# A change to a kernel

A Trainium2 kernel in raw Bass. Each change is traced through the code before it is run; then its result is given, and at the end why.

## The inputs

From the reference program:

~~~python
kernel_name = 'mk_perceiver_d1_seqx_r2_171e0f'
~~~

The reference program's inputs, by name, type and shape:

~~~text
x: float32 [16, 64, 512]
ctx_1024: float32 [16, 1601, 512]
L0_xattn_Wq: float32 [512, 512]
L0_xattn_Wk: float32 [512, 512]
L0_xattn_Wv: float32 [512, 512]
L0_xattn_Wp: float32 [512, 512]
L0_xattn_bp: float32 [512]
L0_attn_Wq: float32 [512, 512]
L0_attn_bq: float32 [512]
L0_attn_Wk: float32 [512, 512]
L0_attn_bk: float32 [512]
L0_attn_Wv: float32 [512, 512]
L0_attn_bv: float32 [512]
L0_attn_Wo: float32 [512, 512]
L0_attn_bo: float32 [512]
L0_ffn_W_fc: float32 [2048, 512]
L0_ffn_W_proj: float32 [512, 2048]
~~~

## The kernel

This version passes the check below. Parts that the changes do not touch are left out, as marked.

~~~python
import numpy as np
import concourse.bass as bass
from concourse import mybir
from contextlib import ExitStack
F32 = mybir.dt.float32
F32R = mybir.dt.float32r
ALU = mybir.AluOpType
ACT = mybir.ActivationFunctionType
AX = mybir.AxisListType
B, N, M, D = 16, 64, 1601, 512
H, DH = 16, 32
FF = 2048
P = 128
DC = D // P
MP = M + M % 2
TOK = B * N
TT = TOK // P
JT = -(-M // P)
# ... lines 19 to 21 left out
KC = -(-MP // KW)
KWL = MP - (KC - 1) * KW
NBLK = H * DH // P
HB = P // DH
HQ = HB * N
# ... lines 27 to 41 left out
SQ = 32
ROW_N = 9
LAST_SUM = 7
PIECES = ((0, 4), (4, 8), (8, JT))
SUMS = JT - 1
LAST_V = (3, 6, 9, VT - 1)
AHEAD_OUT = 4
ROWS_AHEAD, BIASED = 3, 5
# ... lines 50 to 58 left out
    at = place(unit) - RING
    if at in (KEYS, -1):
# ... lines 61 to 66 left out
        mem, spikes = 0.0, 0
# ... lines 68 to 81 left out
def three_passes(pe, out, left, right):
    for c in range(DC):
        for n, (a, b) in enumerate(((0, 0), (1, 0), (0, 1))):
            mm = pe.matmul(out, left(a, c), right(b, c),
                           start=(c == 0 and n == 0), stop=(c == DC - 1 and n == 2))
    return mm
def reached(eng, sem, count):
    if isinstance(count, int) and count <= 0:
        return
    eng.wait_ge(sem, count)
# ... lines 92 to 96 left out
class Context:
    def __init__(self, nc, ctx):
        self.raw = ctx.enter_context(nc.sbuf_tensor("y_raw", [P, DC * MP], F32))
        self.parts = ctx.enter_context(nc.sbuf_tensor("y_parts", [P, 2, DC, MP], F32R))
        self.keep = ctx.enter_context(nc.sbuf_tensor("w_keep", [P, 2, DC, D], F32R))
        raw = self.raw
        parts = self.parts[:].rearrange("p s c m -> p s (c m)")
        self.rows = raw[:, 0:DC * TOK]
# ... lines 105 to 112 left out
        at = BY_QUARTER[t // TILES] + t % TILES * P
        return self.parts[:, s, c, at:at + P]
    def quarter(self, q):
        at, w = kchunk(q)
        return self.raw[:, DC * at:DC * (at + w)].rearrange("p (c m) -> p c m", c=DC)
    def part(self, s, q):
        at, w = kchunk(q)
        return self.parts[:, s, :, at:at + w]
class Shared:
    def __init__(self, nc, ctx, context):
        sb = lambda n, s, d=F32: ctx.enter_context(nc.sbuf_tensor(n, s, d))
        sem = lambda n: ctx.enter_context(nc.semaphore(n))
# ... lines 125 to 128 left out
        self.context = context
# ... lines 130 to 133 left out
def prologue(nc, x, yT, wq, wk, q_dram, sh, ident, ones, s_ps):
    ctx = ExitStack()
    with ctx:
        sb = lambda n, s, d=F32: ctx.enter_context(nc.sbuf_tensor(n, s, d))
        sem = lambda n: ctx.enter_context(nc.semaphore(n))
        HALF = TT // 2
# ... lines 140 to 145 left out
        xnT = sb("p_xnT", [P, 2, DC, TOK], F32R)
# ... lines 147 to 151 left out
        t_ps = [ctx.enter_context(nc.psum_tensor(f"p_t{i}", [P, 512], F32)) for i in range(4)]
# ... lines 153 to 162 left out
        def _(sp):
            def rows(n):
# ... lines 165 to 175 left out
            for n in range(NQ - 1):
                half, i = half_of(n)
# ... lines 178 to 188 left out
        def _(dve):
            def norm(half):
                tiles = range(half * HALF, (half + 1) * HALF)
                at = slice(half * HALF, (half + 1) * HALF)
                step = half * (2 * HALF + 5)
# ... lines 194 to 273 left out
        def _(pe):
            def turn(half):
                for t in range(half * HALF, (half + 1) * HALF):
# ... lines 277 to 279 left out
                    for c in range(DC):
                        mm = pe.transpose(t_ps[t % 4][:, c * P:(c + 1) * P], xs[:, t, c * P:(c + 1) * P], ident[:])
                    mm.then_inc(turned, 1)
            def product(n, c, a, b, start=False, stop=False):
                half, i = half_of(n)
                return pe.matmul(q_bank[n % 4], wq_s[:, a, c, i * P:(i + 1) * P],
                                 xnT[:, b, c, half * HT:(half + 1) * HT], start=start, stop=stop)
            def first_queries(units):
# ... lines 288 to 297 left out
                for n in units:
                    for c in range(DC):
                        mm = product(n, c, 0, 1, stop=(c == DC - 1))
                    mm.then_inc(sh.q_ps, 1)
            def queries(units):
                for n in units:
                    half, i = half_of(n)
# ... lines 305 to 316 left out
def cross_attention(nc, x, yT, y_left, v_left, q_dram, o_dram, wv, wp, bp, awq, sh, ident, ones, s_ps):
    ctx = ExitStack()
    with ctx:
        sb = lambda n, s, d=F32: ctx.enter_context(nc.sbuf_tensor(n, s, d))
        sem = lambda n: ctx.enter_context(nc.semaphore(n))
# ... lines 322 to 325 left out
        with ExitStack() as first:
            first.enter_context(nc.sbuf_tensor("first_blocks", [P, NBLK - 1, JT, HQ], F32))
# ... lines 328 to 355 left out
        def bank(unit):
# ... lines 357 to 369 left out
        def stored(q):
# ... lines 371 to 378 left out
        def _(sp):
            def load(batch, q):
# ... lines 381 to 435 left out
        def _(pool):
            def totals(b, i, tiles=JT):
                done, at = len(PIECES) * (NBLK * b + i), SUMS * (NBLK * b + i)
                acc = fold[:, i, :]
# ... lines 440 to 455 left out
            for t in range(BIASED):
                if t == ROWS_AHEAD:
                    pool.wait_ge(x_late, 16)
                rows = y.w_raw if t < ROWS_AHEAD else x_rows
                pool.tensor_tensor(rows[:, t, :], rows[:, t, :], y.w_raw[:, ROWS_AHEAD, :], ALU.add)
        @block.scalar
        def _(act):
            def key(b, i, c):
# ... lines 464 to 466 left out
                unit = KC * i + c
# ... lines 468 to 602 left out
        def _(dve):
# ... lines 604 to 611 left out
            def wide(i):
# ... lines 613 to 631 left out
            def row_of_peaks(b, i):
                block = NBLK * b + i
                step = ROW_N * block
                first = slice(0, SQ)
# ... lines 636 to 655 left out
            def subtract(b, i):
# ... lines 657 to 743 left out
        def _(pe):
# ... lines 745 to 749 left out
            def keys(b, i, c):
                at, w = kchunk(c)
                unit = KC * i + c
# ... lines 753 to 772 left out
            def scores(b, i, h):
# ... lines 774 to 779 left out
                for t in range(a, z):
                    for g in range(HB):
                        rows = slice(g * DH, (g + 1) * DH)
                        for side in range(2):
                            at = t * P + side * N
                            mm = pe.matmul(s_ps[side * N:(side + 1) * N, g, (t - a) * N:(t - a + 1) * N],
# ... lines 786 to 789 left out
            def weigh(b, i, at=small_ps, summed=JT):
# ... lines 791 to 801 left out
                for g in range(HB):
                    mm = pe.matmul(at[g * DH:(g + 1) * DH, N:2 * N], ones[:, 0:DH], fold[:, i, g * N:(g + 1) * N],
                                   start=True, stop=(summed == JT))
                for t in range(summed, JT):
                    m = jtile(t)
                    for g in range(HB):
                        mm = pe.matmul(at[g * DH:(g + 1) * DH, N:2 * N], ones[0:m, 0:DH],
                                       prob[0:m, i, t, g * N:(g + 1) * N], start=False, stop=(t == JT - 1))
                mm.then_inc(pv_ok, 1)
# ... lines 811 to 889 left out
class OutputAndNorm:
    HALF = TT // 2
    def __init__(self, nc, ctx, tag, x, xnT, rows, ident, product, turn, there=0, biased_rows=None):
        sb = lambda n, s, d=F32: ctx.enter_context(nc.sbuf_tensor(f"{tag}_{n}", s, d))
        sem = lambda n: ctx.enter_context(nc.semaphore(f"{tag}_{n}"))
        self.x, self.xnT, self.ident = x, xnT, ident
# ... lines 896 to 898 left out
        self.biased, self.added, self.step, self.var_ok, self.root_ok = (
            sem("biased"), sem("added"), sem("step"), sem("var"), sem("root"))
        self.xn_ok, self.full, self.turned, self.hi_ok, self.lo_ok = (
            sem("xn_ok"), sem("full"), sem("turned"), sem("hi_ok"), sem("lo_ok"))
# ... lines 903 to 906 left out
    def pe_turn(self, pe, tiles):
        for t in tiles:
            pe.wait_ge(self.xn_ok, t + 1)
            if t >= 4:
                pe.wait_ge(self.lo_ok, t - 3)
            for c in range(DC):
                mm = pe.transpose(self.turn[t][:, c * P:(c + 1) * P], self.xn[:, t, c * P:(c + 1) * P],
                                  self.ident[:])
            mm.then_inc(self.turned, 1)
    def act_root(self, act, half):
        at = slice(half * self.HALF, (half + 1) * self.HALF)
        act.wait_ge(self.var_ok, half + 1)
        act.activation(self.ve[:, 1, at], self.ve[:, 0, at], ACT.Sqrt).then_inc(self.root_ok, 1)
    def act_high(self, act, tiles):
        for t in tiles:
            act.wait_ge(self.turned, t + 1)
            act.activation(self.xnT[:, 0, :, t * P:(t + 1) * P],
                           self.turn[t].rearrange("p (c q) -> p c q", c=DC), ACT.Copy).then_inc(self.hi_ok, 1)
    def dve_low(self, dve, tiles):
        for t in tiles:
            dve.wait_ge(self.hi_ok, t + 1)
            dve.tensor_tensor(self.xnT[:, 1, :, t * P:(t + 1) * P],
                              self.turn[t].rearrange("p (c q) -> p c q", c=DC),
                              self.xnT[:, 0, :, t * P:(t + 1) * P].bitcast(F32), ALU.subtract).then_inc(self.lo_ok, 1)
    def dve_add(self, dve, tiles):
        x = self.x
        for t in tiles:
# ... lines 934 to 936 left out
            else:
                reached(dve, self.biased, t + 1 - BIASED)
                row = self.biased_rows[:, t, :] if t < ROWS_AHEAD else self.xn[:, t, :]
            reached(dve, self.full, t + 1 - self.there)
            dve.tensor_tensor(x[:, t, :], self.product[t], row, ALU.add).then_inc(self.added, 1)
            dve.wait_ge(self.added, t + 1)
            dve.bn_stats(self.stats[:, t, :], x[:, t, :]).then_inc(self.step, 1)
            self.n += 1
    def dve_norm(self, dve, half):
        mv, ve, step = self.mv, self.ve, self.step
        tiles = range(half * self.HALF, (half + 1) * self.HALF)
        at = slice(half * self.HALF, (half + 1) * self.HALF)
        dve.wait_ge(step, self.n)
        for t in tiles:
            dve.bn_aggr(mv[:, t, :], self.stats[:, t, :]).then_inc(step, 1)
            self.n += 1
        dve.wait_ge(step, self.n)
        dve.tensor_scalar_add(ve[:, 0, at], mv[:, at, 1], EPS).then_inc(self.var_ok, 1)
        dve.wait_ge(self.root_ok, half + 1)
        dve.reciprocal(ve[:, 2, at], ve[:, 1, at]).then_inc(step, 1)
        self.n += 1
        for out, a, b in ((3, 2, 2), (4, 3, 0)):
            dve.wait_ge(step, self.n)
            dve.tensor_tensor(ve[:, out, at], ve[:, a, at], ve[:, b, at], ALU.mult).then_inc(step, 1)
            self.n += 1
        dve.wait_ge(step, self.n)
        dve.tensor_scalar(ve[:, 3, at], ve[:, 4, at], -0.5, 1.5, ALU.mult, ALU.add).then_inc(step, 1)
        self.n += 1
        dve.wait_ge(step, self.n)
        dve.tensor_tensor(ve[:, 4, at], ve[:, 2, at], ve[:, 3, at], ALU.mult).then_inc(step, 1)
        self.n += 1
        dve.wait_ge(step, self.n)
        for t in tiles:
            dve.tensor_scalar(self.xn[:, t, :], self.x[:, t, :], mv[:, t, 0:1], ve[:, 4, t:t + 1],
                              ALU.subtract, ALU.mult).then_inc(self.xn_ok, 1)
def attention_and_feed_forward(nc, x, attn_w, attn_b, wo, bo, alibi, w_ffn, context, x_sb, xnT, ident, out, s_ps):
# ... lines 973 to 992 stand in the diff
        sb = lambda n, s, d=F32: ctx.enter_context(nc.sbuf_tensor(n, s, d))
        sem = lambda n: ctx.enter_context(nc.semaphore(n))
        bv_sb, b_col = sb("bv_sb", [P, D]), sb("b_col", [P, 2, NBLK])
        small = sb("sa_small", [P, CHAIN, 3, H])
        t_bank = ctx.enter_context(nc.psum_tensor("t_bank", [P, 512], F32))[:]
        o_banks = ctx.enter_context(nc.psum_tensor("o_banks", [P, 2, 512], F32))
        ring = ctx.enter_context(nc.psum_tensor("ring_bank", [P, 512], F32))[:]
        wide = [s_ps[:, n, :] for n in range(4)]
        o_bank = [o_banks[:, n, :] for n in range(2)]
        o_ps = o_banks[:, :, 0:4 * N].rearrange("p a (b i q) -> p a b i q", b=2, i=2)
        co = OutputAndNorm(nc, ctx, "co", x_sb, xnT, context.rows, ident, wide + [ring] + wide[1:], [t_bank] + o_bank + wide[:1] + [t_bank] + o_bank + [ring], AHEAD_OUT,
                           context.w_raw)
        so = OutputAndNorm(nc, ctx, "so", x_sb, xnT, context.rows, ident,
                           [ring] * HALF + [t_bank, ring, t_bank, o_bank[0]], wide + wide)
        with ExitStack() as attn:
            sa = lambda n, s, d=F32: attn.enter_context(nc.sbuf_tensor(n, s, d))
            qT, kT = sa("qT", [P, NBLK, TOK]), sa("kT", [P, NBLK, TOK])
            al_sb = sa("al_sb", [P, 4, 4 * N])
            w_qk = sa("aw_raw", [P, 2, DC, D])
# ... lines 1012 to 1018 stand in the diff
        v_sb = context.rows.rearrange("p (t d) -> p t d", t=TT)
        v_sw = w_qk[:].rearrange("p a c e -> p (a c) e")
# ... lines 1021 to 1029 stand in the diff
                                                        sem("v_full"), sem("v_out"))
        wo_in, wo_hi, wo_lo, al_in = sem("wo_in"), sem("wo_hi"), sem("wo_lo"), sem("al_in")
        sw_in = [sem(f"sa_sw_in{n}") for n in range(TT // 2)]
        s_full, s_out, max_ok, sub_ok, exp_ok = sem("sa_s_full"), sem("sa_s_out"), sem("sa_max"), sem("sa_sub"), sem("sa_exp")
        sum_ok, rec_ok, pr_ok = sem("sa_sum"), sem("sa_rec"), sem("sa_pr")
        turned, pT_ok, pv_ok, o_hi, o_lo = (sem("sa_turned"), sem("sa_pT"), sem("sa_pv"), sem("sa_o_hi"), sem("sa_o_lo"))
# ... lines 1036 to 1044 stand in the diff
        def turn_bank(t, n):
            bank = t_bank if t < 5 else wide[2 * ((t - 5) % 2) + n]
            return bank.rearrange("p (j b q) -> p j b q", j=4, b=2)
        def qk_unit(u):
            return u // 8, u // 4 % 2, u % 4
        def qk_bank(u):
# ... lines 1051 to 1077 stand in the diff
                at = slice(2 * pair, 2 * pair + 2)
                sp.wait_ge(v_out, 2 * pair + 2)
                sp.dma_start(v_sw[0:N, at, :], v_sb[N:P, at, :]).then_inc(sw_in[pair], 16)
                sp.dma_start(v_sw[N:P, at, :], v_sb[0:N, at, :]).then_inc(sw_in[pair], 16)
            sp.dma_start(bo_row, bo.rearrange("(a d) -> a d", a=1).broadcast_to((P, D))).then_inc(bo_in, 16)
            sp.dma_start(w_raw[1], attn_w[1].rearrange("(c p) e -> p c e", p=P)).then_inc(aw_in[1], 16)
            for n, b in enumerate(attn_b[:2]):
                sp.dma_start(b_col[:, n, :], b).then_inc(b_in, 16)
            sp.dma_start(bv_sb[:], attn_b[2].rearrange("(a d) -> a d", a=1).broadcast_to((P, D))).then_inc(bv_in, 16)
            sp.dma_start(al_sb[:].rearrange("p g k -> p (g k)"), alibi.broadcast_to((P, H * N))).then_inc(al_in, 16)
            sp.wait_ge(co.biased, TT - BIASED)
            sp.wait_ge(co.added, ROWS_AHEAD)
            sp.dma_start(w_raw[2], attn_w[2].rearrange("(c p) e -> p c e", p=P)).then_inc(aw_in[2], 16)
            sp.wait_ge(aw_lo, 2)
            sp.dma_start(context.w_raw, wo.rearrange("(c p) e -> p c e", p=P)).then_inc(wo_in, 16)
# ... lines 1093 to 1102 stand in the diff
            sp.wait_ge(stored, 16 * TT)
        @block.gpsimd
        def _(pool):
            def subtract(t):
                k = t % CHAIN
                pool.wait_ge(max_ok, t + 1)
                pool.tensor_tensor(sc[:, k], sc[:, k], small[:, k, 0, :].unsqueeze(2).broadcast_to((P, H, N)),
                                   ALU.subtract).then_inc(sub_ok, 1)
            def divide(t):
                k = t % CHAIN
                pool.wait_ge(rec_ok, t + 1)
                pool.tensor_tensor(sc[:, k], sc[:, k], small[:, k, 2, :].unsqueeze(2).broadcast_to((P, H, N)),
                                   ALU.mult).then_inc(pr_ok, 1)
            for t in range(BIASED, TT):
                pool.tensor_tensor(co.xn[:, t, :], co.xn[:, t, :], bp_row, ALU.add).then_inc(co.biased, 1)
            pool.wait_ge(bo_in, 16)
            for t in range(TT):
                pool.wait_ge(co.xn_ok, t + 1)
                pool.tensor_tensor(x_sb[:, t, :], x_sb[:, t, :], bo_row, ALU.add).then_inc(so.biased, 1)
            subtract(0)
            subtract(1)
            divide(0)
            subtract(2)
            divide(1)
            divide(2)
            subtract(3)
            divide(3)
            subtract(4)
            subtract(5)
            divide(4)
            divide(5)
            subtract(6)
# ... lines 1135 to 1144 stand in the diff
                act.wait_ge(aw_in[n], 16)
                act.activation(w_s[n][:, 0], w_raw[n], ACT.Copy).then_inc(aw_hi, 1)
            def qk(u):
                half, n, i = qk_unit(u)
                act.wait_ge(qk_full, u + 1)
                act.activation((qT, kT)[n][:, i, half * 512:(half + 1) * 512], qk_bank(u), ACT.Identity,
# ... lines 1151 to 1154 left out
            def copy(t, n):
                if n == 0:
                    reached(act, pv_ok, t - 1)
                act.wait_ge(turned, 2 * t + n + 1)
                act.activation(pT[:, t % 2, 4 * n:4 * n + 4], turn_bank(t, n), ACT.Copy).then_inc(pT_ok, 1)
            def high(t):
                act.wait_ge(pv_ok, t + 1)
                for a in range(2):
# ... lines 1163 to 1179 stand in the diff
            act.wait_ge(co.full, TT - AHEAD_OUT)
            attention_weights(1)
            act.wait_ge(b_in, 32)
            for u in range(4):
                qk(u)
            co.act_high(act, range(HALF, TT))
# ... lines 1186 to 1189 left out
            act.activation(context.keep[:, 0], context.w_raw, ACT.Copy).then_inc(wo_hi, 1)
# ... lines 1191 to 1228 left out
            weights(0)
            high(6)
            weights(1)
            copy(7, 0)
            copy(7, 1)
            so.act_root(act, 0)
            high(7)
            weights(2)
            so.act_high(act, range(HALF))
            so.act_root(act, 1)
            for n in range(ALL + 1):
# ... lines 1240 to 1263 stand in the diff
                dve.wait_ge(aw_hi, n)
                dve.tensor_tensor(w_s[n][:, 1], w_raw[n], w_s[n][:, 0].bitcast(F32), ALU.subtract).then_inc(aw_lo, 1)
            def value(t):
                dve.wait_ge(v_full, t + 1)
                dve.tensor_tensor(v_sb[:, t, :], v_bank(t), bv_sb[:], ALU.add).then_inc(v_out, 1)
            def soft(t):
# ... lines 1270 to 1273 left out
                elif t == CHAIN - 1:
                    dve.wait_ge(so.biased, TT)
                dve.scalar_tensor_tensor(sc[:, k].rearrange("p (g i) n -> p g (i n)", g=4), s_ps[:, :, 0:4 * N],
                                         SCALE, al_sb[:], ALU.mult, ALU.add).then_inc(s_out, 1)
                dve.wait_ge(s_out, t + 1)
                dve.tensor_reduce(small[:, k, 0, :], sc[:, k], AX.X, ALU.max).then_inc(max_ok, 1)
            def normal(t):
                k = t % CHAIN
                dve.wait_ge(exp_ok, t + 1)
                dve.tensor_reduce(small[:, k, 1, :], sc[:, k], AX.X, ALU.add).then_inc(sum_ok, 1)
                dve.wait_ge(sum_ok, t + 1)
                dve.reciprocal(small[:, k, 2, :], small[:, k, 1, :]).then_inc(rec_ok, 1)
            def low(t):
                dve.wait_ge(o_hi, t + 1)
                for a in range(2):
# ... lines 1289 to 1326 stand in the diff
            co.dve_add(dve, range(HALF, TT))
            co.dve_norm(dve, 1)
            attention_weights(1)
            co.dve_low(dve, range(HALF, TT))
# ... lines 1331 to 1338 left out
            dve.tensor_tensor(context.keep[:, 1], context.w_raw, context.keep[:, 0].bitcast(F32),
                              ALU.subtract).then_inc(wo_lo, 1)
# ... lines 1341 to 1363 left out
            so.dve_add(dve, range(0, 1))
            low(4)
            so.dve_add(dve, range(1, 2))
            normal(7)
            low(5)
            so.dve_add(dve, range(2, 3))
            low(6)
            so.dve_add(dve, range(3, 4))
            so.dve_norm(dve, 0)
            so.dve_add(dve, range(4, 5))
            low(7)
            so.dve_add(dve, range(5, 6))
# ... lines 1376 to 1430 stand in the diff
                for t in tiles:
                    if t > AHEAD_OUT:
                        pe.wait_ge(co.added, t - AHEAD_OUT + 1)
                    co.pe_product(pe, t, context.attended, context.keep)
            def qk(u):
                half, n, i = qk_unit(u)
                reached(pe, aw_lo, n)
                pe.wait_ge(co.lo_ok, HALF * (half + 1))
                if u == 0:
                    pass
                elif u < 4:
                    pe.wait_ge(co.added, HALF + u + 1)
                elif u < 8:
                    pe.wait_ge(qk_out, u - 3)
                elif u < 10:
                    pe.wait_ge(v_out, u - 7)
                elif u > 10:
# ... lines 1448 to 1450 left out
                three_passes(pe, qk_bank(u), lambda a, c: w_s[n][:, a, c, i * P:(i + 1) * P],
                             lambda a, c: xnT[:, a, c, half * 512:(half + 1) * 512]).then_inc(qk_full, 1)
            def value(t):
                pe.wait_ge(aw_lo, 2)
                if t < 2:
                    pe.wait_ge(co.lo_ok, TT)
                elif t == 2:
# ... lines 1458 to 1460 left out
                three_passes(pe, v_bank(t), lambda a, c: xnT[:, a, c, t * P:(t + 1) * P],
                             lambda a, c: w_s[2][:, a, c, :]).then_inc(v_full, 1)
            def scores(t):
                if t % HALF == 0:
                    pe.wait_ge(qk_out, 8 * (t // HALF + 1))
                reached(pe, s_out, t)
                for i in range(4):
                    for g in range(4):
                        rows = slice(g * DH, (g + 1) * DH)
                        for b in range(2):
                            at = slice(t * P + b * N, t * P + (b + 1) * N)
                            mm = pe.matmul(s_ps[b * N:(b + 1) * N, g, i * N:(i + 1) * N], qT[rows, i, at],
                                           kT[rows, i, at], start=True, stop=True)
                mm.then_inc(s_full, 1)
            def transposes(t, n):
# ... lines 1476 to 1481 left out
                elif t < 7:
# ... lines 1483 to 1485 left out
                bank = turn_bank(t, n)
                for j in range(4):
                    mm = pe.transpose(bank[:, j].rearrange("p b q -> p (b q)"),
                                      sc[:, t % CHAIN, 2 * (4 * n + j):2 * (4 * n + j + 1)].rearrange(
                                          "p h n -> p (h n)"), ident[:])
                mm.then_inc(turned, 1)
            def weigh(t):
# ... lines 1493 to 1495 left out
                reached(pe, o_lo, t)
                for pair in range(2):
                    for b in range(2):
                        for a in range(2):
                            rows, i = slice(a * N, (a + 1) * N), 2 * pair + a
                            for g in range(4):
                                v = v_sb if a == b else v_sw
                                mm = pe.matmul(o_ps[g * DH:(g + 1) * DH, a, b, pair, :],
                                               v[rows, t, (4 * i + g) * DH:(4 * i + g + 1) * DH],
                                               pT[rows, t % 2, 2 * g + pair, b, :], start=True, stop=True)
                mm.then_inc(pv_ok, 1)
            def self_out(t):
# ... lines 1508 to 1511 left out
                elif t < 4:
                    pe.wait_ge(so.added, t)
                elif t == 4:
                    pe.wait_ge(pT_ok, 10)
                elif t < 7:
# ... lines 1517 to 1552 stand in the diff
            for u in range(4):
                qk(u)
            co.pe_turn(pe, range(HALF, TT))
# ... lines 1556 to 1608 left out
            self_out(4)
            weigh(7)
            self_out(5)
# ... lines 1612 to 1628 stand in the diff
    with ctx:
        sb = lambda n, s, d=F32: ctx.enter_context(nc.sbuf_tensor(n, s, d))
        ident, ones = sb("ident", [P, P]), sb("ones", [P, P])
        context = Context(nc, ctx)
        s_ps = ctx.enter_context(nc.psum_tensor("s_ps", [P, HB, 512], F32))
        with ExitStack() as first:
            sh = Shared(nc, first, context)
            prologue(nc, x, yT, xwq, xwk, q_dram, sh, ident, ones, s_ps)
            cross_attention(nc, x, yT, y_left, v_left, q_dram, o_dram, xwv, xwp, xbp, awq, sh, ident, ones, s_ps)
        x_sb = sb("x_sb", [P, TT, D])
        xnT = sb("xnT", [P, 2, DC, TOK], F32R)
        attention_and_feed_forward(nc, x, (awq, awk, awv), (abq, abk, abv), awo, abo, alibi, w_ffn, context, x_sb,
                                   xnT, ident, out, s_ps)
def kernel(x, ctx_1024, L0_xattn_Wq, L0_xattn_Wk, L0_xattn_Wv, L0_xattn_Wp, L0_xattn_bp, L0_attn_Wq, L0_attn_bq,
# ... lines 1643 to 1645 left out
    y = np.zeros((B, D, MP), np.float32)
# ... lines 1647 to 1652 left out
    fc = np.asarray(L0_ffn_W_fc).reshape(FF // P, P, DC, P).transpose(0, 3, 2, 1).reshape(FF // P, P, D)
    proj = np.asarray(L0_ffn_W_proj).T.reshape(FF // P, P, D)
# ... lines 1655 to 1661 left out
    arrays = {
        "x": np.asarray(x).reshape(TOK, D), "yT": np.concatenate(quarters, axis=2), "y_left": left,
# ... lines 1664 to 1680 left out
~~~

## The check

Each version is built for the chip and then run in the instruction-level simulator with its race detector on. The run must end, and the outputs must be finite and agree with the reference within bounds. A version can fail by a data race, a semaphore race, a deadlock, NaN or inf, wrong values, a read of memory that it has not written, or a refusal by the build. The simulator fills memory that was never written with NaN and refuses most reads of bytes that still belong to an earlier tile.

## Change 1, to the kernel above

~~~diff
--- before.py
+++ after.py
@@ -973,20 +973,23 @@
     CHAIN = 3
     FB = FF // P
     STEPS, BETA = 5, 0.9
-    GROUPS = [range(0, 4), range(4, 6), range(6, 8)]
-    LAST_TILES = GROUPS[-1]
-    BANKS = [(0, 1, 2, 3), (0, 1), (2, 3)]
-    ALL = len(GROUPS) * FB
     LEVELS = spike_levels(STEPS, BETA)
     OPS = STEPS + 1
-    PER_BLOCK = 2
-    RAW, WIDE, OWN, HELD, AS, HS, HB = 3, 6, 5, 13, 2, 3, 4
-    MISSING = FB - HELD
-    LOADS = FB + MISSING * (len(GROUPS) - 1)
-    LEAD = 3
+    RAW, WS, PS, AS, HS, HB = 3, 4, 9, 2, 3, 4
+    AGAIN = FB - PS
+    LOADS = FB + AGAIN
+    EARLY_UNITS = [(0, 0), (1, 0), (2, 0), (3, 0), (0, 1), (1, 1), (2, 1), (3, 1)]
+    HIDDEN = EARLY_UNITS + [(f, half) for f in range(WS, FB) for half in range(2)]
+    UNIT = {unit: n for n, unit in enumerate(HIDDEN)}
+    ALL = len(HIDDEN)
+    KEPT = FB - HS
+    SPLIT_LATE = [UNIT[f, 1] for f in range(KEPT, FB)]
+    SPLITS = [n for n in range(ALL) if n not in SPLIT_LATE] + SPLIT_LATE
+    LATE_ORDER = [*range(AGAIN, FB), *range(AGAIN)]
+    LAST_W = D // 2
     HALF = OutputAndNorm.HALF
-    AHEAD, LAG = 3, 3
-    EARLY = 1
+    EARLY, LEAD = 1, 3
+    OWN = 10
     QK = 2 * NBLK * 2
     ctx = ExitStack()
     with ctx:
@@ -1012,7 +1015,7 @@
             sc = sa("sa_chain", [P, CHAIN, H, N])
         f_raw = sb("f_raw", [P, RAW, 2 * D])
         h_s = sb("f_h", [P, HS, 2, 512], F32R)
-        w_own = sb("f_w", [P, OWN, 2, 2 * D], F32R)
+        h_own = sb("f_h_late", [P, OWN, 2, D], F32R)
         bias_rows = sc[:, CHAIN - 1].rearrange("p h n -> p (h n)")
         bp_row, bo_row = context.w_raw[:, ROWS_AHEAD, :], bias_rows[:, D:2 * D]
         w_raw, w_s = [w_qk[:, 0], w_qk[:, 1], context.w_raw], context.w_side
@@ -1021,9 +1024,12 @@
         pT = context.w_raw.rearrange("p c e -> p (c e)").rearrange("p (k j b n) -> p k j b n", k=2, j=H // 2, b=2)
         att = xnT
         relu, sq = context.w_raw[:, 0:2], context.w_raw[:, 2:4]
-        y_sb = context.rows.rearrange("p (t d) -> p t d", t=TT)
-        acc = y_sb[:, len(GROUPS[0]):]
+        rows = context.rows.rearrange("p (s w) -> p s w", w=D)
+        acc = rows[:, TT - 1, :]
+        wide_slots = context.parts[:].rearrange("p s c m -> p s (c m)")
+        keep_slots = context.keep[:].rearrange("p s c e -> p s (c e)")
         y_ps, h_ps = wide, [o_bank[1], ring, t_bank, o_bank[0]]
+        late_ps, rest_ps = h_ps, wide[0]
         bo_in, b_in, bv_in = sem("bo_in"), sem("b_in"), sem("bv_in")
         aw_in = {n: sem(f"aw_in{n}") for n in (1, 2)}
         aw_hi, aw_lo, qk_full, qk_out, v_full, v_out = (sem("aw_hi"), sem("aw_lo"), sem("qk_full"), sem("qk_out"),
@@ -1036,9 +1042,8 @@
         w_in = [sem(f"f_w_in{n}") for n in range(RAW)]
         w_hi, w_lo, h_full, relu_ok, sq_ok, h_hi, h_lo = (sem("f_w_hi"), sem("f_w_lo"), sem("f_h_full"), sem("f_relu"),
                                                           sem("f_sq"), sem("f_h_hi"), sem("f_h_lo"))
-        y_part, y_out, spike, done, stored = (sem("f_y_part"), sem("f_y_out"), sem("f_spike"), sem("f_done"),
-                                              sem("f_stored"))
-        last_first, y_tile = sem("f_last_first"), sem("f_y_tile")
+        y_part, y_done, spike, done, stored = (sem("f_y_part"), sem("f_y_done"), sem("f_spike"), sem("f_done"),
+                                               sem("f_stored"))
         block = ctx.enter_context(nc.Block())
         def att_tile(a, c, t):
             return att[:, a, c, t * P:(t + 1) * P]
@@ -1051,27 +1056,31 @@
             return wide[u % 4] if u < 8 else t_bank if u == 9 else ring
         def v_bank(t):
             return t_bank if t == 1 else ring
-        def load_of(n):
-            return n % FB + MISSING * (n // FB)
-        def last_use(load):
-            return load - HELD + (FB - MISSING) * ((load - HELD) // MISSING)
-        def place_of(load):
-            slot = load % HELD
-            if slot < WIDE:
-                return context.parts[:].rearrange("p s c m -> p s (c m)")[:, :, slot * 2 * D:(slot + 1) * 2 * D]
-            if slot < WIDE + OWN:
-                return w_own[:, slot - WIDE]
-            at = (slot - WIDE - OWN) * 2 * D
-            return context.keep[:].rearrange("p s c e -> p s (c e)")[:, :, at:at + 2 * D]
-        def tokens(n):
-            tiles = GROUPS[n // FB]
-            return slice(tiles[0] * P, (tiles[-1] + 1) * P), len(tiles) * P
-        def h_place(n):
-            w = tokens(n)[1]
-            at = w * (n // HS % 2) if n // FB == len(GROUPS) - 1 else 0
-            return h_s[:, n % HS, :, at:at + w]
-        def h_before(n):
-            return n - HS if n < ALL - FB + HS else n - 2 * HS
+        def wide_slot(n):
+            return wide_slots[:, :, n * D:(n + 1) * D]
+        def hidden_weights(f):
+            return wide_slot(2 * (f % WS))
+        def out_weights(f):
+            n = f % PS
+            if n <= WS:
+                return wide_slot(2 * n + (n < WS))
+            return keep_slots[:, :, (n - WS - 1) * D:(n - WS) * D]
+        def weights_again(f):
+            return xnT.rearrange("p s c t -> p s (c t)")[:, :, f * D:(f + 1) * D]
+        def h_place(f, half):
+            if half == 0 or f >= KEPT:
+                return h_s[:, f % HS]
+            if f < OWN:
+                return h_own[:, f]
+            return wide_slot(f - OWN + 2 * WS + 1)
+        def squares(n):
+            return rows[:, SPLIT_LATE.index(n), :] if n in SPLIT_LATE else sq[:, n % AS]
+        def parts_of(n):
+            return SPLITS.index(n) + 1
+        def both(f):
+            return f < WS
+        def split_of(f, second):
+            return 2 * f + 1 + (second or both(f))
         @block.sync
         def _(sp):
             def swapped(pair):
@@ -1093,10 +1102,17 @@
             for pair in range(TT // 2):
                 swapped(pair)
             sp.wait_ge(s_full, TT)
-            for n in range(LOADS):
-                if n >= RAW:
-                    sp.wait_ge(w_lo, n - RAW + 1)
-                sp.dma_start(f_raw[:, n % RAW, :], w_ffn[n % FB]).then_inc(w_in[n % RAW], 16)
+            def room(n):
+                if n >= FB + RAW:
+                    sp.wait_ge(w_lo, 2 * FB + n - FB - RAW + 1)
+                elif n >= RAW:
+                    sp.wait_ge(w_lo, split_of(n - RAW, True))
+            for n in range(FB):
+                room(n)
+                sp.dma_start(f_raw[:, n % RAW, :], w_ffn[n]).then_inc(w_in[n % RAW], 16)
+            for n in range(FB, LOADS):
+                room(n)
+                sp.dma_start(f_raw[:, n % RAW, 0:D], w_ffn[n - FB][:, D:2 * D]).then_inc(w_in[n % RAW], 16)
             for t in range(TT):
                 sp.wait_ge(done, t + 1)
                 sp.dma_start(out[t * P:(t + 1) * P, :], x_sb[:, t, :]).then_inc(stored, 16)
@@ -1135,10 +1151,17 @@
             divide(6)
             subtract(7)
             divide(7)
-            for n in range(LOADS):
-                w = place_of(n)
-                pool.wait_ge(w_hi, n + 1)
-                pool.tensor_tensor(w[:, 1], f_raw[:, n % RAW, :], w[:, 0].bitcast(F32), ALU.subtract).then_inc(w_lo, 1)
+            def weights_low(w, n, at, count, step):
+                pool.wait_ge(w_hi, count)
+                pool.tensor_tensor(w[:, 1], f_raw[:, n % RAW, at], w[:, 0].bitcast(F32), ALU.subtract).then_inc(w_lo, step)
+            for f in range(FB):
+                if both(f):
+                    weights_low(wide_slots[:, :, 2 * f * D:2 * (f + 1) * D], f, slice(0, 2 * D), split_of(f, True), 2)
+                else:
+                    weights_low(hidden_weights(f), f, slice(0, D), split_of(f, False), 1)
+                    weights_low(out_weights(f), f, slice(D, 2 * D), split_of(f, True), 1)
+            for f in range(AGAIN):
+                weights_low(weights_again(f), FB + f, slice(0, D), 2 * FB + f + 1, 1)
         @block.scalar
         def _(act):
             def attention_weights(n):
@@ -1163,17 +1186,28 @@
                     dst = att[:, 0, a::2, t * P:(t + 1) * P].rearrange("p i (b q) -> p b i q", b=2)
                     ins = act.activation(dst, o_ps[:, a], ACT.Copy)
                 ins.then_inc(o_hi, 1)
-            def weights(n):
-                w = place_of(n)
+            def weights_high(w, n, at, step):
                 act.wait_ge(w_in[n % RAW], 16 * (n // RAW + 1))
-                if n >= HELD:
-                    act.wait_ge(y_part, last_use(n) + 1)
-                act.activation(w[:, 0], f_raw[:, n % RAW, :], ACT.Copy).then_inc(w_hi, 1)
+                act.activation(w[:, 0], f_raw[:, n % RAW, at], ACT.Copy).then_inc(w_hi, step)
+            def weights(f):
+                if both(f):
+                    weights_high(wide_slots[:, :, 2 * f * D:2 * (f + 1) * D], f, slice(0, 2 * D), 2)
+                    return
+                act.wait_ge(h_full, UNIT[f - WS, 1] + 1)
+                weights_high(hidden_weights(f), f, slice(0, D), 1)
+                if f >= PS:
+                    act.wait_ge(y_part, f - PS + 1)
+                weights_high(out_weights(f), f, slice(D, 2 * D), 1)
             def hidden_high(n):
-                w = tokens(n)[1]
+                f, half = HIDDEN[n]
                 act.wait_ge(sq_ok, n + 1)
-                reached(act, y_part, h_before(n) + 1)
-                act.activation(h_place(n)[:, 0], sq[:, n % AS, 0:w], ACT.Copy).then_inc(h_hi, 1)
+                if n == SPLIT_LATE[-1]:
+                    act.wait_ge(y_done, HALF)
+                elif n in SPLIT_LATE:
+                    act.wait_ge(y_part, f + 1)
+                elif half == 0 and f >= HS:
+                    act.wait_ge(y_part, f - HS + 1)
+                act.activation(h_place(f, half)[:, 0], squares(n), ACT.Copy).then_inc(h_hi, 1)
             co.act_root(act, 0)
             co.act_high(act, range(HALF))
             co.act_root(act, 1)
@@ -1240,24 +1274,24 @@
                 if n == EARLY:
                     so.act_high(act, range(HALF, TT))
                 if n < ALL:
-                    w = tokens(n)[1]
                     act.wait_ge(h_full, n + 1)
                     if n >= AS:
                         act.wait_ge(sq_ok, n - AS + 1)
-                    act.activation(relu[:, n % AS, 0:w], h_ps[n % HB][:, 0:w], ACT.Relu).then_inc(relu_ok, 1)
-                if n >= 1:
+                    act.activation(relu[:, n % AS], h_ps[n % HB], ACT.Relu).then_inc(relu_ok, 1)
+                if n >= 1 and n - 1 not in SPLIT_LATE:
                     hidden_high(n - 1)
-                if n == FB + AHEAD - 1:
-                    for t, k in zip(GROUPS[0], BANKS[0]):
-                        if t == GROUPS[0][-1]:
-                            act.wait_ge(y_part, FB)
-                        else:
-                            act.wait_ge(y_tile, t + 1)
-                        act.activation(y_sb[:, t, :], y_ps[k], ACT.Copy).then_inc(y_out, 1)
-                if n + LEAD < FB:
-                    weights(n + LEAD)
-                elif n < ALL and n >= FB and n % FB in range(FB // 2, FB // 2 + MISSING):
-                    weights(FB + MISSING * (n // FB - 1) + n % FB - FB // 2)
+                if n == 0:
+                    weights(WS - 1)
+                elif n < ALL and HIDDEN[n][1] == 1:
+                    f = HIDDEN[n][0]
+                    if f < LEAD:
+                        weights(f + WS)
+                    elif f + LEAD < FB and f > LEAD:
+                        weights(f + LEAD)
+            for f in range(AGAIN):
+                if f < HS:
+                    hidden_high(SPLIT_LATE[f])
+                weights_high(weights_again(f), FB + f, slice(0, D), 1)
         @block.vector
         def _(dve):
             def attention_weights(n):
@@ -1289,38 +1323,36 @@
                     dst = att[:, :, a::2, t * P:(t + 1) * P].rearrange("p s i (b q) -> p s b i q", b=2)
                     ins = dve.tensor_tensor(dst[:, 1], o_ps[:, a], dst[:, 0].bitcast(F32), ALU.subtract)
                 ins.then_inc(o_lo, 1)
-            def neuron(t, k, y, total):
-                if k == 0:
-                    return dve.tensor_scalar(total, y, LEVELS[0], None, ALU.is_gt)
-                if k == STEPS:
-                    return dve.scalar_tensor_tensor(x_sb[:, t, :], total, 1.0 / STEPS, x_sb[:, t, :],
-                                                    ALU.mult, ALU.add)
-                return dve.scalar_tensor_tensor(total, y, LEVELS[k], total, ALU.is_gt, ALU.add)
-            def spikes(q):
-                t, k = q // OPS, q % OPS
-                if q:
-                    dve.wait_ge(spike, q)
-                if k == 0 and t < len(GROUPS[0]):
-                    dve.wait_ge(y_out, t + 1)
-                if k == 0 and t == GROUPS[1][0]:
-                    dve.wait_ge(y_part, 2 * FB)
-                y = y_sb[:, t, :] if t < len(GROUPS[0]) else y_ps[BANKS[1][t - GROUPS[1][0]]]
-                neuron(t, k, y, acc[:, 0, :]).then_inc(spike, 1)
-                if k == OPS - 1:
-                    dve.wait_ge(spike, q + 1)
-                    dve.sem_inc(done, 1)
+            def spikes(t, sums, at=slice(0, D), bank=None):
+                for k in range(OPS):
+                    if k == 0:
+                        dve.wait_ge(y_done, sums)
+                    if count[0]:
+                        dve.wait_ge(spike, count[0])
+                    y = (y_ps + late_ps)[t] if bank is None else bank
+                    if k == 0:
+                        mm = dve.tensor_scalar(acc[:, at], y[:, at], LEVELS[0], None, ALU.is_gt)
+                    elif k == STEPS:
+                        mm = dve.scalar_tensor_tensor(x_sb[:, t, at], acc[:, at], 1.0 / STEPS, x_sb[:, t, at],
+                                                      ALU.mult, ALU.add)
+                    else:
+                        mm = dve.scalar_tensor_tensor(acc[:, at], y[:, at], LEVELS[k], acc[:, at], ALU.is_gt, ALU.add)
+                    mm.then_inc(spike, 1)
+                    count[0] += 1
+            def finished():
+                dve.wait_ge(spike, count[0])
+                dve.sem_inc(done, 1)
+            count = [0]
             def square(n):
-                w = tokens(n)[1]
                 dve.wait_ge(relu_ok, n + 1)
-                if n >= AS:
-                    dve.wait_ge(h_lo, n - AS + 1)
-                dve.scalar_tensor_tensor(sq[:, n % AS, 0:w], h_ps[n % HB][:, 0:w], 0.0, relu[:, n % AS, 0:w],
+                if n >= AS and n not in SPLIT_LATE:
+                    dve.wait_ge(h_lo, parts_of(n - AS))
+                dve.scalar_tensor_tensor(squares(n), h_ps[n % HB], 0.0, relu[:, n % AS],
                                          ALU.max, ALU.mult).then_inc(sq_ok, 1)
             def hidden_low(n):
-                w = tokens(n)[1]
-                dve.wait_ge(h_hi, n + 1)
-                dve.tensor_tensor(h_place(n)[:, 1], sq[:, n % AS, 0:w], h_place(n)[:, 0].bitcast(F32),
-                                  ALU.subtract).then_inc(h_lo, 1)
+                place = h_place(*HIDDEN[n])
+                dve.wait_ge(h_hi, parts_of(n))
+                dve.tensor_tensor(place[:, 1], squares(n), place[:, 0].bitcast(F32), ALU.subtract).then_inc(h_lo, 1)
             co.dve_add(dve, range(HALF))
             co.dve_norm(dve, 0)
             co.dve_low(dve, range(HALF))
@@ -1376,55 +1408,21 @@
             so.dve_low(dve, range(HALF))
             so.dve_add(dve, range(6, TT))
             so.dve_norm(dve, 1)
-            q = 0
             for n in range(ALL + 1):
-                end = q
-                if n < ALL and n % FB >= AHEAD:
-                    end = max(q, min(q + PER_BLOCK, OPS * GROUPS[n // FB][0]))
                 if n == EARLY:
                     so.dve_low(dve, range(HALF, TT))
                 if n < ALL:
                     square(n)
-                if q < end:
-                    spikes(q)
-                    q += 1
-                if n >= 1:
+                if n >= 1 and n - 1 not in SPLIT_LATE:
                     hidden_low(n - 1)
-                for q in range(q, end):
-                    spikes(q)
-                q = max(q, end)
-            for q in range(q, OPS * LAST_TILES[0]):
-                spikes(q)
-            first = OPS * LAST_TILES[0]
-            op = [0, 0]
-            sent = [0]
-            def last(j):
-                k = op[j]
-                if k == 0:
-                    dve.wait_ge(*((last_first, 1), (y_part, ALL))[j])
-                else:
-                    dve.wait_ge(spike, first + before[j] + 1)
-                neuron(LAST_TILES[j], k, y_ps[BANKS[-1][j]], acc[:, 1 + j, :]).then_inc(spike, 1)
-                before[j] = sent[0]
-                sent[0] += 1
-                op[j] += 1
-            before = [0, 0]
-            last(0)
-            last(0)
-            last(0)
-            last(0)
-            last(1)
-            last(0)
-            last(1)
-            last(0)
-            last(1)
-            dve.wait_ge(spike, first + before[0] + 1)
-            dve.sem_inc(done, 1)
-            last(1)
-            last(1)
-            last(1)
-            dve.wait_ge(spike, first + before[1] + 1)
-            dve.sem_inc(done, 1)
+            for n in SPLIT_LATE:
+                hidden_low(n)
+            for t in range(TT - 1):
+                spikes(t, t + 1)
+                finished()
+            spikes(TT - 1, TT, slice(0, LAST_W))
+            spikes(TT - 1, TT + 1, slice(LAST_W, D), rest_ps)
+            finished()
         @block.tensor
         def _(pe):
             def cross_out(tiles):
@@ -1517,36 +1515,45 @@
                     pe.wait_ge(so.added, t - 1)
                 so.pe_product(pe, t, att_tile, context.keep)
             def hidden(n):
-                at, w = tokens(n)
-                pe.wait_ge(w_lo, load_of(n) + 1)
+                f, half = HIDDEN[n]
+                at = slice(half * HALF * P, (half + 1) * HALF * P)
+                pe.wait_ge(w_lo, split_of(f, False))
                 if n >= HB:
                     pe.wait_ge(sq_ok, n - HB + 1)
                 elif n >= 1:
                     pe.wait_ge(so.added, TT - HB + n + 1)
-                if n == 0 or n == FB:
-                    pe.wait_ge(so.lo_ok, TT if n else HALF)
-                fc = place_of(load_of(n)).rearrange("p s (m c f) -> p s m c f", m=2, c=DC)
-                three_passes(pe, h_ps[n % HB][:, 0:w], lambda a, c: fc[:, a, 0, c, :],
+                if f == 0:
+                    pe.wait_ge(so.lo_ok, HALF * (half + 1))
+                fc = hidden_weights(f).rearrange("p s (c f) -> p s c f", c=DC)
+                three_passes(pe, h_ps[n % HB], lambda a, c: fc[:, a, c, :],
                              lambda a, c: xnT[:, a, c, at]).then_inc(h_full, 1)
-            def project(n, banks):
-                group, f = n // FB, n % FB
-                pe.wait_ge(h_lo, n + 1)
-                if n == 0:
+            def project(f):
+                pe.wait_ge(h_lo, parts_of(UNIT[f, 0]))
+                pe.wait_ge(w_lo, split_of(f, True))
+                if f == 0:
                     pe.wait_ge(so.lo_ok, TT)
-                if f == 0 and group:
-                    pe.wait_ge(y_out, banks[-1] + 1)
-                for bank in banks:
-                    k = BANKS[group].index(bank)
+                for k in range(HALF):
                     for m, (a, b) in enumerate(((0, 0), (1, 0), (0, 1))):
-                        mm = pe.matmul(y_ps[bank], h_place(n)[:, a, k * P:(k + 1) * P],
-                                       place_of(load_of(n))[:, b, D:2 * D],
+                        mm = pe.matmul(y_ps[k], h_place(f, 0)[:, a, k * P:(k + 1) * P], out_weights(f)[:, b, :],
                                        start=(f == 0 and m == 0), stop=(f == FB - 1 and m == 2))
-                    if bank == BANKS[group][-1]:
+                    if f == FB - 1:
+                        mm.then_inc(y_done, 1)
+                    elif k == HALF - 1:
                         mm.then_inc(y_part, 1)
-                    elif n == FB - 1:
-                        mm.then_inc(y_tile, 1)
-                    elif n == ALL - 1:
-                        mm.then_inc(last_first, 1)
+            def project_late(t, bank, at=slice(0, D)):
+                k = t - HALF
+                for n, f in enumerate(LATE_ORDER):
+                    if t == HALF and n == 0:
+                        pe.wait_ge(h_lo, ALL - len(SPLIT_LATE))
+                    if t == HALF and f >= KEPT:
+                        pe.wait_ge(h_lo, parts_of(UNIT[f, 1]))
+                    if t == HALF and f < AGAIN:
+                        pe.wait_ge(w_lo, 2 * FB + f + 1)
+                    w = weights_again(f) if f < AGAIN else out_weights(f)
+                    for m, (a, b) in enumerate(((0, 0), (1, 0), (0, 1))):
+                        mm = pe.matmul(bank[:, at], h_place(f, 1)[:, a, k * P:(k + 1) * P], w[:, b, at],
+                                       start=(n == 0 and m == 0), stop=(n == FB - 1 and m == 2))
+                mm.then_inc(y_done, 1)
             cross_out(range(AHEAD_OUT, TT - 1))
             co.pe_turn(pe, range(HALF))
             cross_out(range(TT - 1, TT))
@@ -1612,17 +1619,21 @@
             so.pe_turn(pe, range(HALF))
             self_out(6)
             self_out(7)
-            for n in range(ALL + AHEAD + LAG):
-                if n < ALL:
-                    hidden(n)
+            for n in range(ALL):
+                hidden(n)
                 if n == EARLY:
                     so.pe_turn(pe, range(HALF, TT))
-                if AHEAD <= n < ALL - FB + AHEAD:
-                    project(n - AHEAD, BANKS[(n - AHEAD) // FB])
-                elif ALL - FB + AHEAD <= n < ALL + AHEAD:
-                    project(n - AHEAD, BANKS[-1][:1])
-                if n >= ALL - FB + AHEAD + LAG:
-                    project(n - AHEAD - LAG, BANKS[-1][1:])
+                f, half = HIDDEN[n]
+                if half == 1 and f < LEAD:
+                    project(f)
+                elif half == 1 and f > LEAD:
+                    project(f - 1)
+            project(FB - 1)
+            for t in range(HALF, TT - 1):
+                project_late(t, late_ps[t - HALF])
+            project_late(TT - 1, late_ps[-1], slice(0, LAST_W))
+            pe.wait_ge(done, 1)
+            project_late(TT - 1, rest_ps, slice(LAST_W, D))
 def perceiver(nc, x, yT, y_left, xwq, xwk, xwv, xwp, xbp, awq, abq, awk, abk, awv, abv, awo, abo, w_ffn, alibi,
               out, v_left, q_dram, o_dram):
     ctx = ExitStack()
~~~

### Trace

1. Hunks. Constants: FB=16, HALF=4, TT=8, WS=4, PS=9, AGAIN=7, LOADS=23, ALL=32, KEPT=13, OWN=10, HS=3, HB=4, AS=2, LAST_W=256. UNIT[f,half]=8+2(f-4)+half for f>=4; SPLIT_LATE=[27,29,31]; LATE_ORDER=[7..15,0..6].
- `w_own` becomes `h_own` [P,10,2,512].
- `rows`, `acc`=rows[:,7], `wide_slots`, `keep_slots`, `late_ps`=h_ps, `rest_ps`=wide[0].
- `y_out`, `last_first`, `y_tile` go; `y_done` comes.
- New placement helpers.
- SP: `room`, 16 full and 7 half loads.
- Pool: `weights_low`, steps 2 or 1.
- ACT: `weights_high`, `weights`, `hidden_high`; main loop and tail.
- DVE: `spikes`, `square`, `hidden_low`; main loop and tail.
- PE: `hidden`, `project`, `project_late`; main loop and tail.

2. Space. `w_own` held 5·2·1024·4 = 40960 bytes; `h_own` holds 10·2·512·4 = 40960. No growth. `wide_slots` has DC·MP = 6408 columns, so 12 slots of 512 (6144). hidden_weights: slots 0,2,4,6. out_weights n=0..3: slots 1,3,5,7; n=4: slot 8; n=5..8: keep columns 0..2048. h_place(f,1) for f=10,11,12: slots 9,10,11. All disjoint and in range. weights_again(f): xnT columns f·512, up to 3584 of 4096.

3. Order of `weights` on ACT. Before the loop 0,1,2; n=0: 3; n=4,5,6: 4,5,6; n=7 (f=3): none; n=9 (f=4): 7; ... n=25 (f=12): 15. Each adds 2 to w_hi, so after f the count is 2f+2 = split_of(f,True), and the first half gives 2f+1. Pool waits for these and adds the same steps to w_lo. Tail: w_hi 33..39 against `2 * FB + f + 1`. Counts agree; with step 2 the value 1, 3, 5, 7 is never waited for, since both(f) gives 2f+2.

4. f_raw. room(3) waits w_lo>=2 (load 0 split); room(16) waits split_of(13,True)=28, slot 16%3=1=13%3; room(19) waits 33, load 16's split; room(22) waits 36. Pool's increment follows its wait on w_hi, so ACT's read is over too. w_in: load n waits 16·(n//3+1) on its own slot semaphore. Closed.

5. Reuse of weight slots. weights(4) waits h_full>=UNIT[0,1]+1=5, the last reader of slot 0. weights(9) waits y_part>=1 before slot 1; weights(15) y_part>=7 for out slot of f=6. project_late reads out_weights(7..15), n=7,8,0..6, none overwritten later. weights(5) writes keep at n=5 after h_full>=6; PE issued self_out(7), the last reader of keep, before hidden(0), and the Trainium skill, "TensorE: Matmul & The Clock Gate", states that matmuls complete in program order. Closed.

6. weights_again overwrites xnT. ACT waited h_full>=32 at n=31 before the tail, so all hidden reads of xnT are done; Pool follows through w_hi. PE reads after `w_lo >= 2*FB+f+1`. Closed.

7. h_s slots. hidden_high(3) (f=3, half 0) waits y_part>=1. Is that reachable? ACT issues it in iteration n=4, after relu(4). PE: hidden(4) waits sq_ok>=1 and so.lo_ok>=8, then project(0) waits h_lo>=1, w_lo>=2. DVE order: square(0), dve_low, square(1), hidden_low(0): available. y_part=1 follows. Unit 8 (f=4) waits y_part>=2, project(1), issued at n=5, needing h_lo>=2. Unit 10 (f=5) waits y_part>=3. Unit 12 (f=6) waits y_part>=4: project(3) is issued at n=9, needing h_lo>=4 and w_lo>=8. Slot 0 was last used by f=3. Closed; DVE's low write follows h_hi.

8. Cycle test, middle. ACT iteration 9: relu(9), hidden_high(8), weights(7) waits h_full>=8. Iteration 13: weights(9) waits h_full>=UNIT[5,1]+1=12 and y_part>=1. Iteration 25: weights(15) waits h_full>=24, y_part>=7; project(6) issued at n=15. PE hidden(8) needs w_lo>=9, from weights(4) in iteration 4, after hidden_high(3). hidden(30) needs w_lo>=31 from iteration 25. No cycle.

9. SPLITS and sq. parts_of: n<=26 gives n+1; 28→28, 30→29, 27→30, 29→31, 31→32. ACT issues hidden_high 0..26, 28, 30, then 27, 29, 31; DVE the same order. square(28) waits h_lo>=27 (unit 26, slot 0); square(30) waits parts_of(28)=28; hidden_low(28) is issued in iteration 29, earlier. Units 27,29,31 write rows[:,0..2], the v_sb area; its readers are the earlier weigh matmuls and swaps, and so.xn if it lives in `rows` (constructor lines left out), all before hidden(27) on PE, which relu_ok carries. relu slot reuse waits sq_ok>=n-1. Closed.

10. Late splits. hidden_high(27): f=13, slot 1, waits y_part>=14; y_part counts project(0..14), 15 in all, so 14 is project(13). Unit 29: y_part>=15, project(14), issued at n=31, needing h_lo>=parts_of(28)=28. Unit 31: slot 0, waits y_done>=4, the last matmul of project(15), which needs h_lo>=29 and w_lo>=32. Reachable. The tail interleaves weights_high(16) after hidden_high(27), with w_in fed by room(16). Closed.

11. Late PSUM. project_late(4) writes o_bank[1] with a wait h_lo>=29. h_ps[n%4] banks were last read by relu and square of units 28..31. hidden_low(30) is issued in iteration 31 after square(31), so h_lo reaches 29 from an instruction behind square(31) on DVE. Bank 0's reader square(28) is covered by a real chain: hidden_low(28) waited h_hi, which waited sq_ok>=29. t=5 writes `ring` (unit 29) and t=7 o_bank[0] (unit 31) only after t=4 waited parts_of(27..31)=30,31,32, each chained through `sq_ok >= n+1`. Closed by semaphores.

12. acc = rows[:,7]: written first at k=0 after y_done>=1, far behind v_sb[:,7] readers on PE. Each op waits spike>=count. x_sb reads follow DVE's own so.dve_add and norm, chained by xn_ok, lo_ok and y_done.

13. y_done values: 1..4 from project(15) per bank; spikes(0) reads wide[0] while PE writes wide[1], a different bank (512 fp32 each). 5,6,7 for t=4..6; 8 for the first half of t=7; 9 for the rest. `(y_ps + late_ps)[7]`=o_bank[0], columns 0:256; the second half goes to wide[0] columns 256:512 after `pe.wait_ge(done, 1)`, which follows spikes(0). Different banks, so no collision with the DVE read. `done` reaches 8: seven plus one. Increments come from DVE alone, each after a spike wait. start flags open each group at f==0 or n==0; the four project groups lie in four banks.

14. Removed waits. The y_out copies are gone with their readers. `so.lo_ok` waits remain for f==0 (n=0: 4, n=4: 8); project(0) waits so.lo_ok>=8 before writing wide, the turn banks. hidden(1..3) keep the so.added waits 6,7,8. hidden(0)'s o_bank[1] is unchanged. h_own replaces w_own at an address that may alias released attention tiles; first written at unit 4 after sq_ok>=5, behind all attention PE work. Its allocation relative to `attn` is as before. Slots 6,7 written by weights(3) at n=0 were also written there by the old load 3.

15. Values. Every tile sums all 16 f with three passes; the second loads bring `w_ffn[f][:, D:2D]`, the out weights of f=0..6, into columns 0:D, read with slice(0,D). `count` is defined before its first use at call time. ACT operands rows/sq are F32, destinations F32R views.

16. Weighing. No certain fault was found. The riskiest new access is the overwrite of xnT and h_s in the ACT tail and the reuse of wide[0]; these are closed by `act.wait_ge(h_full, n + 1)`, `act.wait_ge(y_part, f + 1)`, `act.wait_ge(y_done, HALF)` and `pe.wait_ge(done, 1)`. The remaining risk lies in left-out lines. The forecast is a pass.

Verdict before the run: it passes the check (chance of passing: 80 in 100).

### Result

The version passed the check. It also gave the right result on a Trainium2 chip.

## Why change 1 passed

A near version failed with a data race:

~~~text
PsumBankConflict: PSUM bank conflict (core 0): DVE READ(o_banks) and the earlier PE WRITE(o_banks) both use PSUM bank 5, partitions 0-31, and nothing orders them: the earlier instruction is PE instruction #17840 and engine DVE is only synchronized with PE instructions through #17820.
Prior Instruction I-8993 :  PE Matmult out=[dt.float32@o_banks_set+256:[[1024, 128], [1, 256]]] in=[dt.float32r@y_parts_set+4352:[[12816, 128], [1, 256]], dt.float32r@f_h_set+1920:[[3072, 128], [1, 128]]] start_tensor_calc=False stop_tensor_calc=False tile_size=(128, 128) tile_position=(0, 0) 
[cut]
~~~

From that version to this one:

~~~diff
--- before.py
+++ after.py
@@ -1030,5 +1030,5 @@
         keep_slots = context.keep[:].rearrange("p s c e -> p s (c e)")
         y_ps, h_ps = wide, [o_bank[1], ring, t_bank, o_bank[0]]
-        late_ps = h_ps
+        late_ps, rest_ps = h_ps, wide[0]
         bo_in, b_in, bv_in = sem("bo_in"), sem("b_in"), sem("bv_in")
         aw_in = {n: sem(f"aw_in{n}") for n in (1, 2)}
@@ -1324,5 +1324,5 @@
                     ins = dve.tensor_tensor(dst[:, 1], o_ps[:, a], dst[:, 0].bitcast(F32), ALU.subtract)
                 ins.then_inc(o_lo, 1)
-            def spikes(t, sums, at=slice(0, D)):
+            def spikes(t, sums, at=slice(0, D), bank=None):
                 for k in range(OPS):
                     if k == 0:
@@ -1330,5 +1330,5 @@
                     if count[0]:
                         dve.wait_ge(spike, count[0])
-                    y = (y_ps + late_ps)[t]
+                    y = (y_ps + late_ps)[t] if bank is None else bank
                     if k == 0:
                         mm = dve.tensor_scalar(acc[:, at], y[:, at], LEVELS[0], None, ALU.is_gt)
@@ -1422,5 +1422,5 @@
                 finished()
             spikes(TT - 1, TT, slice(0, LAST_W))
-            spikes(TT - 1, TT + 1, slice(LAST_W, D))
+            spikes(TT - 1, TT + 1, slice(LAST_W, D), rest_ps)
             finished()
         @block.tensor
@@ -1541,5 +1541,5 @@
                     elif k == HALF - 1:
                         mm.then_inc(y_part, 1)
-            def project_late(t, at=slice(0, D)):
+            def project_late(t, bank, at=slice(0, D)):
                 k = t - HALF
                 for n, f in enumerate(LATE_ORDER):
@@ -1552,5 +1552,5 @@
                     w = weights_again(f) if f < AGAIN else out_weights(f)
                     for m, (a, b) in enumerate(((0, 0), (1, 0), (0, 1))):
-                        mm = pe.matmul(late_ps[k][:, at], h_place(f, 1)[:, a, k * P:(k + 1) * P], w[:, b, at],
+                        mm = pe.matmul(bank[:, at], h_place(f, 1)[:, a, k * P:(k + 1) * P], w[:, b, at],
                                        start=(n == 0 and m == 0), stop=(n == FB - 1 and m == 2))
                 mm.then_inc(y_done, 1)
@@ -1631,7 +1631,8 @@
             project(FB - 1)
             for t in range(HALF, TT - 1):
-                project_late(t)
-            project_late(TT - 1, slice(0, LAST_W))
-            project_late(TT - 1, slice(LAST_W, D))
+                project_late(t, late_ps[t - HALF])
+            project_late(TT - 1, late_ps[-1], slice(0, LAST_W))
+            pe.wait_ge(done, 1)
+            project_late(TT - 1, rest_ps, slice(LAST_W, D))
 def perceiver(nc, x, yT, y_left, xwq, xwk, xwv, xwp, xbp, awq, abq, awk, abk, awv, abv, awo, abo, w_ffn, alibi,
               out, v_left, q_dram, o_dram):
~~~

The tightest place is the last tile, split at `LAST_W` = 256 so that the DVE runs `spikes(TT - 1, TT, slice(0, LAST_W))` while the PE still sums the other half. `late_ps[-1]` is `o_bank[0]`, whose 512 fp32 columns fill one 2 KiB bank.

In the near version both halves went to `late_ps[k][:, at]`. The DVE waited only for `y_done` to reach 8, the first half's last matmul, and then read columns 0:256 while the PE wrote columns 256:512. The message shows this: I-8993 writes `o_banks_set+256`, 256 wide, and the DVE read of `o_banks` is ordered only through #17820, short of #17840. The DVE instruction is cut from the message; it is likely one of those first-half ops.

The rule comes from the message and from the Trainium skill, "PSUM — Partial Sum Buffer": two engines on one bank and quadrant at once collide even on disjoint columns, with an error status and wrong reads or dropped writes. That version on a chip: not run.

The passing version sends the second half to another bank with `project_late(TT - 1, rest_ps, slice(LAST_W, D))`, where `rest_ps` is `wide[0]`, and the DVE reads it there after `y_done` reaches 9. `pe.wait_ge(done, 1)` orders that write behind the reads of `wide[0]` in `spikes` for t=0.

The trace in hindsight. Step 13 decided it: the halves of tile 7 lie in `o_bank[0]` and `wide[0]`, with `pe.wait_ge(done, 1)` before the reuse.

Step 9 recounts correctly: square(28) waits for `h_lo` to reach 27, square(30) waits for 28, and `hidden_low(28)`, issued in iteration 29, supplies that 28.

Steps 9, 12 and 14 rested on left-out lines or guesses: where `so.xn` lives and whether `h_own` aliases attention tiles. The pass in the simulator settles those doubts for the race detector; the chip run gave the right result.

To carry over. When a matmul output is split by columns so that one engine reads the first part while the PE still writes the second, check that the parts lie in different PSUM banks (or quadrants), and that the bank borrowed for the second part has a wait behind its last reader.
